# A change to a kernel

A Trainium2 kernel in Tile. Each change is traced through the code before it is run; then its result is given, and at the end why.

## The inputs

From the reference program:

~~~python
kernel_name = 'mk_gnn_preln_d1_gnn_r8_e85c33'
_drawn_inputs = setup_inputs
def setup_inputs(seed: int=0):
    np.random.seed(seed)
    _w = jnp.asarray
    def _rec_inputs():
        import jax
        import jax.numpy as jnp
        _gk = jax.random.key(seed)
        x = -6.415e-05 + 1 * jax.random.normal(jax.random.fold_in(_gk, 1), (1250, 1024), jnp.float32)
        src = jax.random.randint(jax.random.fold_in(_gk, 2), (20000,), 0, 1250, jnp.int32)
        dst = jax.random.randint(jax.random.fold_in(_gk, 3), (20000,), 0, 1250, jnp.int32)
        _o = jnp.argsort(dst, stable=True)
        src = src[_o]
        dst = dst[_o]
        edge_type_8 = jax.random.randint(jax.random.fold_in(_gk, 12), (20000,), 0, 8, jnp.int32)
        return (x, src, dst, edge_type_8)
    x, src, dst, edge_type_8 = _rec_inputs()
    def _L0_gnn_setup():
        import jax, jax.numpy as jnp
        import numpy as np
        N, D, R, E = (1250, 1024, 8, 10000)
        def _rgcn(x, edge_index, edge_type, weight, root, bias):
            src, dst = (edge_index[0], edge_index[1])
            msgs = x[src]
            out = x @ root + bias
            n = x.shape[0]
            for r in range(weight.shape[0]):
                mask = (edge_type == r).astype(x.dtype)
                sums = jax.ops.segment_sum(msgs * mask[:, None], dst, num_segments=n)
                cnt = jax.ops.segment_sum(mask, dst, num_segments=n)
                mean = sums / jnp.maximum(cnt, 1.0)[:, None]
                out = out + mean @ weight[r]
            return out
        key = jax.random.key(seed)
        ks = jax.random.split(key, 8)
        s = 1.0 / np.sqrt(D)
        x = jax.random.normal(ks[0], (N, D), dtype=jnp.float32)
        edge_index = jax.random.randint(ks[1], (2, E), 0, N, dtype=jnp.int64)
        edge_type = jax.random.randint(ks[2], (E,), 0, R, dtype=jnp.int64)
        weight = jax.random.normal(ks[3], (R, D, D), dtype=jnp.float32) * s
        root = jax.random.normal(ks[4], (D, D), dtype=jnp.float32) * s
        bias = jnp.zeros((D,), dtype=jnp.float32)
        w_gate = jax.random.normal(ks[5], (2 * D, D), dtype=jnp.float32) * (1.0 / np.sqrt(2 * D))
        b_gate = jnp.zeros((D,), dtype=jnp.float32)
        return {'x': x, 'edge_index': edge_index, 'edge_type': edge_type, 'weight': weight, 'root': root, 'bias': bias, 'w_gate': w_gate, 'b_gate': b_gate}
    _L0_gnn_all = _L0_gnn_setup()
    _L0_gnn_in = {k: v for k, v in _L0_gnn_all.items() if k in ('weight', 'root', 'bias', 'w_gate', 'b_gate')}
    del _L0_gnn_all
    return {'x': x, 'src': src, 'dst': dst, 'edge_type_8': edge_type_8, 'L0_gnn_weight': _L0_gnn_in['weight'], 'L0_gnn_root': _L0_gnn_in['root'], 'L0_gnn_bias': _L0_gnn_in['bias'], 'L0_gnn_w_gate': _L0_gnn_in['w_gate'], 'L0_gnn_b_gate': _L0_gnn_in['b_gate']}
def setup_inputs(seed=0):
    import zlib
    import numpy as np
    out = dict(_drawn_inputs(seed))
    spreads = {'L0_gnn_bias': (0.0, 0.1), 'L0_gnn_b_gate': (0.0, 0.1)}
    factors = {}
    for name, (base, spread) in spreads.items():
        noise = np.random.default_rng([zlib.crc32(name.encode()), seed]).standard_normal(out[name].shape)
        drawn = base * np.exp(spread * noise) if base else spread * noise
        out[name] = jnp.asarray(drawn.astype(out[name].dtype))
    for name, factor in factors.items():
        out[name] = (out[name] * factor).astype(out[name].dtype)
    return out
~~~

## The kernel

This version passes the check below. Parts that the changes do not touch are left out, as marked.

~~~python
from contextlib import ExitStack
from itertools import zip_longest
import concourse.bass as bass
import concourse.tile as tile
from concourse import mybir
from concourse.masks import make_identity
from concourse._compat import with_exitstack
# ... lines 8 to 13 stand in the diff
EPS = 1e-5
@with_exitstack
def tile_rgcn_highway(
    ctx: ExitStack,
    tc: tile.TileContext,
    x: bass.AP,
    src: bass.AP,
    dst: bass.AP,
    etype: bass.AP,
    weight: bass.AP,
    root: bass.AP,
    bias: bass.AP,
    w_gate: bass.AP,
    b_gate: bass.AP,
    out: bass.AP,
):
    nc = tc.nc
    eng = mybir.EngineType
    ctx.enter_context(tc.manual_schedule(
        engines={eng.PE, eng.DVE, eng.Activation, eng.Pool, eng.SP}))
    P = 128
    N, D = x.shape
    R = weight.shape[0]
    E = src.shape[0]
    KC = D // P
    KQ = KC // 2
    Q = D // 2
    H = Q // 2
    ND = -(-N // P)
    NP = ND // 2
    NCH = -(-E // P)
    EL = E - (NCH - 1) * P
    G = 2
    R0 = (0, 5, R)
    K = ((28, 14, 13, 12, 11, 10, 9, 8, 7, 6), (20, 10, 8, 7, 7, 6, 5, 5, 4, 3))
    EARLY = 3
    SLOTS = max(max(k) for k in K)
    MORE = 4
    KEYS = ND * P
    NHI = G * ND
    FAR = 1 << 20
    CG = 4
    AT = 4
    GOT = 5
    UB = 4
    LATE = 4
    IDLE = 12
    A11, A12, A22, S1, S2, S3, S4 = range(7)
    A21 = S3
    no_wait = mybir.DependencyQuery.ANY_SYNC
    def nrows(d):
        return min(P, N - d * P)
    def block(d):
        return slice(d * P, d * P + nrows(d))
    def nedges(c):
        return P if c < NCH - 1 else EL
    const = ctx.enter_context(tc.tile_pool(name="const", bufs=1))
    keep = ctx.enter_context(tc.tile_pool(name="keep", bufs=1))
    wpool = ctx.enter_context(tc.tile_pool(name="wpool", bufs=1))
    rows = ctx.enter_context(tc.tile_pool(name="rows", bufs=4))
    dram = ctx.enter_context(tc.tile_pool(name="dram", bufs=1, space=bass.MemoryType.DRAM))
    psum = ctx.enter_context(tc.tile_pool(name="psum", bufs=1, space=bass.MemoryType.PSUM))
    h_dram = dram.tile([N, D], F32, name="h_dram")
    u_dram = [dram.tile([N, D], F32, name=f"u_dram{g}") for g in range(G - 1)]
    hr_dram = dram.tile([N, D], F32, name="hr_dram")
    z_dram = dram.tile([N, D], F32, name="z_dram")
    xh_dram = dram.tile([N, D], F32, name="xh_dram")
    last_dram = dram.tile([N, D], F32, name="last_dram")
    keys_dram = dram.tile([NCH * P], I32, name="keys_dram")
    los_dram = dram.tile([NCH * P], I32, name="los_dram")
    y = [dram.tile([(R0[g + 1] - R0[g]) * N, D], F32, name=f"y{g}") for g in range(G)]
    table = dram.tile([G * KEYS * SLOTS, 1], I32, name="table")
    table_more = dram.tile([G * KEYS * MORE, 1], I32, name="table_more")
    edges_dram = dram.tile([3, P, NCH], F32, name="edges_dram")
    val_dram = dram.tile([G, KEYS], F32, name="val_dram")
    node_dram = [dram.tile([KEYS, 1], I32, name=f"node_dram{g}") for g in range(G)]
    def bank():
        return psum.tile([P, 512], F32, name="ps", bufs=4)
    def lead():
        return psum.tile([P, 512], F32, name="ps_b", bufs=2)
    wbuf = [wpool.tile([P, KQ, Q], F32, name=f"w{i}") for i in range(9)]
    class Factors:
        def __init__(self, w, old=None):
            self.w, self.old = w, old
        def load(self, i, j, to, queue=None, k=slice(0, KQ)):
# ... lines 99 to 103 left out
        def load_first(self, k=slice(0, KQ)):
# ... lines 105 to 116 left out
            self.of = {A11: p["b11"], A12: p["b21"], S4: p["b22"], S1: p["t1"], S2: p["t2"],
                       S3: p["t3"], A22: p["t4"]}
# ... lines 119 to 137 left out
    class Second:
        def __init__(self, f, i):
# ... lines 140 to 149 left out
            self.a11, self.a12, self.a21, self.a22 = [
                h_op[i + o][:, A12, k:k + 2] for o in (0, 1) for k in (0, 2)]
# ... lines 152 to 155 left out
        def left(self):
            nc.vector.tensor_add(self.s1, self.a21, self.a22)
            nc.vector.tensor_sub(self.s2, self.s1, self.a11)
# ... lines 159 to 165 left out
        def first(self):
            self.b, self.c = [bank()[:, :H] for _ in range(2)]
            self.add(self.b, self.a11, self.b11, True)
            nc.scalar.copy(self.p1_p6[:, :H], self.b)
            self.add(self.c, self.s1, self.t1, True)
            nc.scalar.copy(self.p5, self.c)
        def sixth(self):
            self.add(self.b, self.s2, self.t2)
            nc.scalar.copy(self.p1_p6[:, H:], self.b)
            self.add(self.c, self.s4, self.b22)
        def seventh(self):
            self.add(self.b, self.s3, self.t3)
            nc.scalar.copy(self.p7, self.b)
# ... lines 179 to 193 left out
    class Third:
        def __init__(self, f, i, room):
# ... lines 196 to 198 left out
            self.a11, self.a12, self.a21, self.a22 = [
                h_op[i + o][:, S4, k:k + 2] for o in (0, 1) for k in (0, 2)]
# ... lines 201 to 204 left out
            nc.vector.tensor_sub(self.s2, self.s1, self.a11)
            nc.vector.tensor_sub(self.t2, self.b22, self.t1)
        def next_sums(self):
            nc.vector.tensor_sub(self.s1, self.a11, self.a21)
            nc.vector.tensor_sub(self.t1, self.b22, self.b12)
            nc.vector.tensor_sub(self.s2, self.a12, self.s2)
            nc.vector.tensor_sub(self.t2, self.b21, self.t2)
        def hold(self):
            self.c0 = psum.tile([P, CG, P], F32, name="ps_n", bufs=1).rearrange("p c k -> p (c k)")
            return self.c0
        def second(self, c):
            Second.add(self, c[:, :H], self.a12, self.b21)
        def first(self, p):
            self.b = psum.tile([P, CG, P], F32, name="ps_q", bufs=1).rearrange(
                "p c k -> p (c k)")[:, :H]
            self.c = bank()[:, :H]
            self.p = p
            Second.add(self, self.b, self.a11, self.b11, True)
            nc.scalar.copy(self.p[:, :H], self.b)
            Second.add(self, self.c, self.s1, self.t1, True)
            Second.add(self, self.b, self.s2, self.t2)
            nc.scalar.copy(self.p[:, H:], self.b)
        def last(self, c):
            Second.add(self, self.b, self.s1, self.t1)
            Second.add(self, self.c0[:, H:], self.s2, self.b22)
            Second.add(self, c[:, :H], self.a22, self.t2)
        def first_to(self, to):
            nc.vector.tensor_add(to, to, self.p)
            nc.vector.tensor_add(to[:, H:], to[:, H:], self.c)
        def fifth_to(self, to):
            nc.vector.tensor_add(to[:, H:], to[:, H:], self.c)
        def last_to(self, to, to1, c):
            nc.vector.tensor_add(to, to, self.c0)
            nc.vector.tensor_add(to1, to1, c)
            nc.vector.tensor_add(to1.rearrange("p (a n) -> p a n", a=2),
                                 to1.rearrange("p (a n) -> p a n", a=2),
                                 self.b[:, None, :].to_broadcast([P, 2, H]))
    class First:
        def __init__(self, f, i, room, p5):
            b = f.place["b11"]
            self.b11, self.b12, self.b21, self.b22 = [
                b[:, k:k + 2, c:c + H] for k in (0, 2) for c in (0, H)]
            self.a11, self.a12, self.a21, self.a22 = [
                h_op[i + o][:, A11, k:k + 2] for o in (0, 1) for k in (0, 2)]
            self.t1, self.t2, self.s1, self.s2 = room
            self.p5 = p5
        def sums(self):
            Third.sums(self)
        def next_sums(self):
            Third.next_sums(self)
        def early(self):
            self.to0 = lead()
            self.x, y = bank()[:, :H], bank()[:, :H]
            Second.add(self, self.x, self.a11, self.b11, True)
            nc.scalar.copy(self.to0[:, :H], self.x)
            Second.add(self, y, self.s1, self.t1, True)
            nc.scalar.copy(self.p5, y)
            Second.add(self, self.to0[:, :H], self.a12, self.b21)
            Second.add(self, self.x, self.s2, self.t2)
            nc.vector.tensor_add(self.to0[:, H:], self.x, self.p5)
        def late(self):
            self.to1 = lead()
            Second.add(self, self.x, self.s1, self.t1)
            nc.scalar.copy(self.to1.rearrange("p (a n) -> p a n", a=2),
                           self.x[:, None, :].to_broadcast([P, 2, H]))
            Second.add(self, self.to0[:, H:], self.s2, self.b22)
            Second.add(self, self.to1[:, :H], self.a22, self.t2)
            return self.to0
        def fifth_to(self):
            nc.vector.tensor_add(self.to1[:, H:], self.to1[:, H:], self.p5)
    def transposed(aop, part, of, n, relu=False):
        for half, to in enumerate(((A11, A12), (A21, A22))[part]):
            p = bank().rearrange("p (k f) -> p k f", k=KQ)
            for i in range(KQ):
                k = KQ * half + i
                nc.tensor.transpose(p[:, i, :n], of[:n, k * P:(k + 1) * P], ident[:n, :n])
            to_n, p_n = aop[:, to, :, :n], p[:, :, :n]
            if half and relu:
                nc.vector.tensor_scalar_max(to_n, p_n, 0.0)
            elif half:
# ... lines 285 to 290 stand in the diff
        for k in parts:
            to, add, a, b = ((S1, True, A21, A22), (S2, False, S1, A11), (S4, False, A12, S2),
                             (S3, False, A11, A21))[k]
            (nc.vector.tensor_add if add else nc.vector.tensor_sub)(aop[:, to], aop[:, a],
                                                                     aop[:, b])
    def product(aop, w, to, between=lambda j: None, last=None, pieces=1, whole=True,
                fill=None, second=None, third=None, inner=None, first=None, early=None, own=(),
                aside=None, head=False, lone=False):
        c11, c12 = to[0][:, :Q], to[0][:, Q:]
        c21, c22 = to[1][:, :Q], to[1][:, Q:]
        step = [0]
        def add(b, i, fresh=False, at=slice(0, Q), ks=range(KQ)):
            for k in ks:
                nc.tensor.matmul(b[:, at], aop[:, i, k, :], w.of[i][:, k, at],
                                 start=(fresh and k == 0), stop=(k == KQ - 1),
                                 skip_group_check=True)
        def done():
            between(step[0])
            step[0] += 1
        def filled(name):
            if fill and name in fill and fill[name]():
                done()
        def p3():
            add(c, S4)
            if third:
                third(c)
            else:
                nc.vector.tensor_add(c12, c12, c)
            done()
            filled("third")
        def p7():
            d = c21 if third is None else aside()
            add(b, S3)
            nc.scalar.copy(d, b)
            nc.vector.tensor_add(c22, c if lone else c22, d)
            done()
            filled("seventh")
            return d
        def held(name):
            if name not in own:
                return bank()
            return psum.tile([P, CG, P], F32, name=name, bufs=1).rearrange("p c k -> p (c k)")
        def p2(a=None):
            if a is None:
                a = held("ps_q")
                add(a, A12, True)
            else:
                add(a, A12, ks=range(KQ // 2, KQ))
            nc.vector.tensor_add(c11, c11, a)
            done()
        def p1():
            if first is None:
                b = lead()
                add(b, A11, True)
            else:
                b = first.late() if head else first.to1
            nc.scalar.copy(c11, b)
            done()
            filled("first")
            return b
        def p5(c=None):
            if c is None:
                c = inner.hold() if inner and inner.holds else held("ps_n")
                add(c, S1, True)
            else:
                add(c, S1, ks=range(KQ // 2, KQ))
            if not lone:
                nc.scalar.copy(c22, c)
            done()
            filled("fifth")
            return c
        if first and head and early is None and "first" not in fill:
            c = inner.hold() if inner else bank()
            add(c, S1, True, ks=range(KQ // 2))
            b = p1()
            p5(c)
        elif first and head:
            c = p5()
            b = p1()
        else:
# ... lines 371 to 376 left out
        nc.scalar.copy(c12, b)
        done()
        filled("sixth")
        if lone:
            a = held("ps_q")
            add(a, A12, True, ks=range(KQ // 2))
            p7()
            p2(a)
        elif whole and not third:
# ... lines 386 to 389 left out
        else:
# ... lines 391 to 401 left out
            elif not early and not head:
# ... lines 403 to 405 left out
        if lone:
            add(b, A22)
            nc.scalar.copy(c21, b)
            done()
            p3()
        elif pieces == 1:
            add(b, A22)
            if last:
                last(b, 0)
            else:
                nc.scalar.copy(c21, b)
        else:
            for j in reversed(range(pieces)):
                at = slice(j * Q // pieces, (j + 1) * Q // pieces)
                b = bank()
                add(b, A22, True, at)
# ... lines 422 to 445 left out
    def step(s, i, between=lambda j: None, second=None):
        two = paired(s, i)
        if (s, i) == (NM - 2, NP - 1):
            t = [h_op[k][:, S2:S3 + 1].rearrange("p a k f -> p (a k f)") for k in (2, 3)]
# ... lines 450 to 466 left out
        def beside(j):
# ... lines 468 to 473 left out
            if two and i % 2 == 0 and j == 3:
                waiting_first[s, i].fifth_to()
                if i == 0:
                    waiting[0][0].left()
# ... lines 478 to 486 left out
            if two and (i, j) == (1, 6):
                Second(fac[s], 2).left()
# ... lines 489 to 493 left out
            if i == NP - 1:
                if j == 0:
                    new.load_b22()
                elif j == 1:
                    new.make_t1()
                elif j == 3:
                    new.load_b21()
                elif j == 4:
                    new.make_t2()
                elif j == 5 and not coming:
                    new.make_t3()
                elif j == 6 and coming:
# ... lines 506 to 522 left out
        if two:
# ... lines 524 to 539 left out
            elif i == 1:
# ... lines 541 to 551 left out
            elif i == 2 and q:
# ... lines 553 to 556 left out
            elif i == 2:
# ... lines 558 to 561 left out
            elif q:
# ... lines 563 to 571 left out
        product(h_op[i], fac[s], t, between=beside, whole=not two, fill=fill, second=second,
# ... lines 573 to 575 left out
        for part in range(2):
# ... lines 577 to 596 left out
    h_op = [keep.tile([P, 7, KQ, P], F32, name=f"h_op{i}") for i in range(NP)]
    def rows_of(to, of, at, op=OP.bypass):
        nc.gpsimd.indirect_dma_start(
            out=to, out_offset=None, in_=of,
            in_offset=bass.IndirectOffsetOnAxis(ap=at, axis=0), compute_op=op)
    def to_rows(of, frm, at, group):
        nc.gpsimd.memset(apart, 0.0)
        ins = nc.gpsimd.indirect_dma_start(
            out=of, out_offset=bass.IndirectOffsetOnAxis(ap=at, axis=0), in_=frm, in_offset=None)
        tc.declare_no_dep(ins.ins, query=no_wait, group=group, reason="rows differ")
        tc.add_to_no_dep_group(group, ins.ins)
    def slot_rows(g, of, to):
        for d in range(ND):
            rows_of(to[:, d, :], of, node_key[:, g, d:d + 1])
# ... lines 611 to 654 left out
    room = [keep.tile([P, 2, n], F32, name=f"inner{k}") for k, n in enumerate((H, H, P, P))]
    p5_room = keep.tile([P, H], F32, name="inner4")
    with ExitStack() as early:
# ... lines 658 to 660 left out
        def load_x(i, part, t=None, pieces=1):
# ... lines 662 to 669 left out
        def scratch(i, part):
            return h_op[i][:, 2 * part:2 * part + 2].rearrange("p a k f -> p (a k f)")
# ... lines 672 to 722 left out
        def factored(i, blocks):
            for part in range(2):
                transposed(h_op[i], part, blocks[part].ht, blocks[part].n)
# ... lines 726 to 735 left out
        x2 = [load_x(2, 0, h_op[2][:, S1:S2 + 1].rearrange("p a k f -> p (a k f)")), load_x(2, 1)]
# ... lines 737 to 741 left out
        for name, of, pad in (("dst", dst, G * KEYS), ("typ", etype, R), ("src", src, 0)):
            t = ix0.tile([P, 2, P], I32, name=f"e_{name}")
            nc.gpsimd.memset(t[:, 1, :], pad)
            nc.sync.dma_start(t[:, 0, :], of[:P * P].rearrange("(c p) -> c p", p=P))
            nc.sync.dma_start(t[:C2 - 1, 1, :],
                              of[P * P:(NCH - 1) * P].rearrange("(c p) -> c p", p=P))
            nc.sync.dma_start(t[C2 - 1:C2, 1, :EL], of[None, (NCH - 1) * P:])
# ... lines 749 to 758 left out
        transposed(h_op[0], 0, b0[0].ht, b0[0].n, True)
# ... lines 760 to 762 left out
        def second_block():
            transposed(h_op[0], 1, b0[1].ht, b0[1].n)
            fac[0].make_t1(slice(0, 2))
            left(h_op[0], (0,))
            fac[0].make_t1(slice(2, KQ))
            left(h_op[0], (1,))
            fac[0].make_t2(slice(0, 2))
            fac[0].make_t2(slice(2, KQ))
            left(h_op[0], (2, 3))
# ... lines 772 to 786 left out
        before = ix1.tile([P, P], F32, name="before")
# ... lines 788 to 791 left out
        def columns():
# ... lines 793 to 810 left out
            for to, of in ((keys_dram, key_i), (los_dram, lo_i)):
                nc.sync.dma_start(to[:P * P].rearrange("(c p) -> c p", p=P), of[:, 0, :])
                nc.sync.dma_start(to[P * P:].rearrange("(c p) -> c p", p=P), of[:C2, 1, :])
# ... lines 814 to 825 left out
            for of, to in ((key, key_col), (row, row_col)):
                p = bank()
                nc.tensor.transpose(p[:, :P], of[:, 0, :], ident)
                nc.tensor.transpose(p[:, P:P + C2], of[:C2, 1, :], ident[:C2, :C2])
# ... lines 830 to 848 left out
        def slots(ix):
# ... lines 850 to 889 left out
            def load_keys(j):
                c0, m = j * CG, len(chunks(j))
                for name, of, bufs in (("k_bc", keys_dram, 5), ("l_bc", los_dram, 3)):
                    t = now.setdefault(j, {})[name] = ix.tile([P, CG, P], I32, name=name,
                                                              bufs=bufs)
                    nc.sync.dma_start(t[:, :m, :].rearrange("p c e -> p (c e)"),
                                      of[None, c0 * P:(c0 + m) * P].to_broadcast([P, m * P]))
# ... lines 897 to 900 left out
            def as_bf16(j):
                s_b = now[j]["s_b"] = ix.tile([P, CG, 2, NHI], BF16, name="s_b", bufs=3)
                for to, k, n in parts_seen(j):
                    if n:
                        nc.scalar.copy(s_b[:, to:to + n, 0], seen[:, k:k + n])
# ... lines 906 to 932 left out
            def place(j):
                cs, o = chunks(j), now.pop(j)
# ... lines 935 to 937 left out
                for i, c in enumerate(cs):
# ... lines 939 to 964 left out
            for j in range(ng + 3):
                for f, of in ((one_hots, j), (load_keys, j + 1), (as_bf16, j - 2),
# ... lines 967 to 971 left out
                    elif 0 <= of < ng:
                        f(of)
# ... lines 974 to 1005 left out
        def norms():
# ... lines 1007 to 1015 left out
            left(h_op[1])
# ... lines 1017 to 1033 left out
            left(h_op[2])
# ... lines 1035 to 1044 left out
            left(h_op[3])
# ... lines 1046 to 1050 left out
            for part in range(2):
# ... lines 1052 to 1061 left out
                transposed(h_op[4], part, b.ht, b.n)
                b.with_x()
                yield
            left(h_op[4])
            first_part.close()
        def index():
# ... lines 1068 to 1071 left out
            for k, t in enumerate((key_col, row_col.bitcast(F32), rank)):
# ... lines 1073 to 1084 left out
    with ExitStack() as edges_part:
# ... lines 1086 to 1090 left out
        def got():
            t = gpool.tile([P, D], F32, name="got")
            if fresh[0]:
                nc.gpsimd.memset(t, 0.0)
                fresh[0] -= 1
            return t
        def weights(g):
            t_w = got()[:, :ND * SLOTS].rearrange("p (d k) -> p d k", k=SLOTS)
            yield from slot_weights(g, idx[:, g], w_of[:, g], t_w, drc)
        def counts(g):
            t = got()
# ... lines 1102 to 1107 left out
        def add_slot(u, g, d, k, at, w):
            n = nrows(d)
            t = got()
# ... lines 1111 to 1116 left out
        us = {}
# ... lines 1118 to 1127 left out
        def edges(g, blocks, to, late=0, more={}):
# ... lines 1129 to 1131 left out
            reads = [max(-1, starts[b] - (9 if d in more else 5),
                         leaves[b - UB] if b >= UB else -1) for b, d in enumerate(blocks)]
            u, then = {}, {}
            for t in range(-1, leaves[-1] + 4):
                for b, d in enumerate(blocks):
# ... lines 1137 to 1139 left out
                for b, d in enumerate(blocks):
# ... lines 1141 to 1144 left out
                for b, d in enumerate(blocks):
# ... lines 1146 to 1167 left out
        def passes_needed():
            far_k = got()[:, :NHI]
# ... lines 1170 to 1186 left out
        def largest(of, to):
            p = bank()
            nc.tensor.transpose(p[:1, :P], of, ident)
# ... lines 1190 to 1221 left out
        class Passes:
            def __init__(self):
                scratch, edges_of = got(), got()
# ... lines 1225 to 1230 left out
                for k, t in enumerate((self.key_col, row_col, self.done)):
# ... lines 1232 to 1295 left out
                                skip_runtime_bounds_check_because="no more passes than edges")
        with tc.If(passes > 0):
            def further(g, d, ks, at, w):
                n = nrows(d)
                u = upool.tile([P, D], F32, name="u")
                rows_of(u[:n], u_dram[-1][:, :], node[:n, g, d:d + 1])
                for k in ks:
                    add_slot(u, g, d, k, at, w)
                nc.gpsimd.indirect_dma_start(
                    out=u_dram[-1][:, :],
                    out_offset=bass.IndirectOffsetOnAxis(ap=node[:n, g, d:d + 1], axis=0),
                    in_=u[:n], in_offset=None)
            for g in range(G):
                for d in range(ND):
                    if K[g][d] < SLOTS:
                        further(g, d, range(K[g][d], SLOTS), idx[:, g], w_of[:, g])
            p = Passes()
            with tc.For_i(0, passes, 1):
                p.to_table()
                for g in range(G):
                    slot_rows(g, more_rows, p.at)
                    for _ in slot_weights(g, p.at, p.w, p.t, drc):
                        pass
                    for d in range(ND):
                        further(g, d, range(MORE), p.at, p.w)
                p.next()
        LG = G - 1
        HELD = 4
        def to_last(d, u):
            n = nrows(d)
            nc.sync.dma_start(last_dram[d * P:d * P + n, :], u[:n])
        def add_hr(d, u):
            n = nrows(d)
            t = got()
            rows_of(t[:n], hr_dram[:, :], node[:n, LG, d:d + 1])
            us[d] = u
            return lambda: nc.vector.tensor_add(u[:n], u[:n], t[:n])
        def place_of(what, i, part):
            o = ("z", "d").index(what)
            if i % 2:
                w = fac[NM - 1].spare[o].rearrange("p k n -> p (k n)")
                return w[:, part * D:(part + 1) * D]
            return h_op[2 + o][:, 2 * part:2 * part + 2].rearrange("p a k f -> p (a k f)")
        def pair(i):
            return [(part, 2 * i + part, nrows(2 * i + part)) for part in range(2)]
        hs, xhs, adds, outs = {}, {}, [], []
        def scatter_outs():
            while outs:
                d, t = outs.pop(0)
                n = nrows(d)
                to_rows(out, t[:n], node[:n, LG, d:d + 1], "out")
        PIECES = ((2, Q), (4, H), (4, 0))
        piece_at = small.tile([P, len(PIECES)], I32, name="piece_at")
        for k, (m, o) in enumerate(PIECES):
            nc.vector.tensor_scalar(piece_at[:, k:k + 1], node[:, LG, ND - 1:], float(m),
                                    float(o * m // D), op0=OP.mult, op1=OP.add)
        def scatter_piece(o, t):
            m = dict((o, m) for m, o in PIECES)[o]
            k = PIECES.index((m, o))
            n = nrows(ND - 1)
            to_rows(out.rearrange("n (m c) -> (n m) c", m=m), t[:n, o:o + D // m],
                    piece_at[:n, k:k + 1], "out")
        def gate_bias(i):
            for part, d, n in pair(i):
                nc.sync.dma_start(place_of("z", i, part)[:n],
                                  b_gate[None, :].to_broadcast([n, D]))
        def gate_rows(i, j):
            if j == 2 and i + 1 < NP:
                gate_bias(i + 1)
            if j == 0:
                for part, d, n in pair(i):
                    xhs[part] = got()
                    rows_of(xhs[part][:n], xh_dram[:, :], node[:n, LG, d:d + 1])
            if j == (0 if i else 3):
                for part, d, n in pair(i):
                    rows_of(place_of("z", i, part)[:n], z_dram[:, :], node[:n, LG, d:d + 1],
                            OP.add)
            elif j == (2 if i else 5):
                for part, d, n in pair(i):
                    zt, dt = place_of("z", i, part), place_of("d", i, part)
# ... lines 1376 to 1394 stand in the diff
                    u = new_u(d)
                    nc.sync.dma_start(u[:n], last_dram[d * P:d * P + n, :])
                    adds.append(add_hr(d, u))
            elif j == 2:
                while adds:
                    adds.pop(0)()
        def with_hr(d):
            return 0 < d < HELD
        def first_hr(d, u):
            n = nrows(d)
            rows_of(u[:n], hr_dram[:, :], node[:n, LG, d:d + 1], OP.add)
        def keep_u(d, u):
            us[d] = u
        blocks = [*range(HELD, ND), *range(HELD)]
        last = edges(LG, blocks, lambda d, u: (keep_u if with_hr(d) else add_hr if d < HELD
                                               else to_last)(d, u), LATE,
                     {d: first_hr for d in blocks if with_hr(d)})
        next(last)
        between = spread(last, LATE + sum(K[LG]) + GOT + 4, 7 * ((NM - 2 - s) * NP + NP - i))
        while s < NM - 1:
            def beside_h(j):
                between(j)
                if (s, i, j) == (NM - 2, NP - 1, 4):
                    gate_bias(0)
                if (s, i) == (NM - 2, NP - 1):
                    gate_u(0, j)
            step(s, i, beside_h)
            s, i = next(steps, (NM, 0))
        for i in range(NP):
            t = [rows.tile([P, D], F32, name="row") for _ in range(2)]
            def finish(part, of, c0, more=None):
                d = 2 * i + part
                n = nrows(d)
                at = slice(c0, c0 + of.shape[-1])
                to = t[part][:n, at]
                if more is None:
                    nc.vector.tensor_mul(to, of[:n], place_of("d", i, part)[:n, at])
                    nc.vector.tensor_add(to, to, place_of("z", i, part)[:n, at])
                else:
                    nc.vector.tensor_mul(more[:n], of[:n], place_of("d", i, part)[:n, at])
                    nc.vector.tensor_add(to, to, more[:n])
            def beside_u(j):
                if i == 0 and j == 0:
                    fac[NM - 1].make_t4()
                gate_rows(i, j)
                if j == 1:
                    scatter_outs()
                if i + 2 < NP:
                    gate_load(i + 2, j)
                if j == (3 if i else 5):
                    finish(0, t[0][:, Q:], Q)
                if j == (4 if i else 5):
                    finish(1, t[1][:, Q:], Q)
                if j == 5:
                    finish(0, t[0][:, :Q], 0)
                    outs.append((2 * i, t[0]))
                if i + 1 < NP:
                    gate_u(i + 1, j)
            def beside_last(j):
                gate_rows(i, j)
                if j == 1:
                    scatter_outs()
                elif j == 3:
                    finish(0, t[0][:, :Q], 0)
                    finish(0, t[0][:, Q:], Q)
                elif j == 4:
                    finish(1, t[1][:, Q:], Q)
                    scatter_piece(Q, t[1])
                elif j == 5:
                    outs.append((2 * i, t[0]))
                    scatter_outs()
            def finish_last(of, c0, more=None):
                finish(1, of, c0, more)
                if more is not None:
                    scatter_piece(c0, t[1])
            if i < NP - 1:
                product(h_op[i % 2], fac[NM - 1], t, between=beside_u,
                        own=("ps_n", "ps_q"),
                        last=lambda *of: finish(1, *of))
                outs.append((2 * i + 1, t[1]))
            else:
                product(h_op[i % 2], fac[NM - 1], t, between=beside_last, last=finish_last,
                        own=("ps_n", "ps_q"),
                        pieces=2, second=lambda: None,
                        aside=lambda: got()[:, :Q],
                        third=lambda c: finish(0, c, Q, got()[:, :Q]))
# ... lines 1481 to 1498 left out
~~~

## The check

Each version is built for the chip and then run in the instruction-level simulator with its race detector on. The run must end, and the outputs must be finite and agree with the reference within bounds. A version can fail by a data race, a semaphore race, a deadlock, NaN or inf, wrong values, a read of memory that it has not written, or a refusal by the build. The simulator fills memory that was never written with NaN and refuses most reads of bytes that still belong to an earlier tile. Tile gives a tile its slot at its first write; tiles of one tag take their slots in the order in which the code first writes them, while other ready work may be reordered; a deadlock over slots is found when the kernel is built.

## Change 1, to the kernel above

~~~diff
--- before.py
+++ after.py
@@ -8,6 +8,7 @@
 F32 = mybir.dt.float32
 BF16 = mybir.dt.bfloat16
 I32 = mybir.dt.int32
+U16 = mybir.dt.uint16
 AF = mybir.ActivationFunctionType
 OP = mybir.AluOpType
 AX = mybir.AxisListType
@@ -285,6 +286,21 @@
                 nc.vector.tensor_copy(to_n, p_n)
             else:
                 nc.scalar.activation(to_n, p_n, AF.Relu if relu else AF.Copy)
+            if n < P:
+                nc.gpsimd.memset(aop[:, to, :, n:], 0.0)
+    def in_halves(of, n, to):
+        if n < P:
+            nc.gpsimd.memset(to[n // 32 * 32:], 0.0)
+        nc.scalar.copy(to.bitcast(U16)[:n].rearrange("p (h c) -> p h c", h=2),
+                       of.bitcast(U16)[:n].rearrange("p (c h) -> p h c", h=2))
+    def turned(of, to):
+        nc.sync.dma_start_transpose(to.bitcast(U16).rearrange("p (c r) -> p c r", r=P),
+                                    of.bitcast(U16))
+    def whole_again(aop, part, of, n):
+        of = of.bitcast(U16).rearrange("p (h a k r) -> p h a k r", h=2, a=2, r=P)
+        for a, to in enumerate(((A11, A12), (A21, A22))[part]):
+            nc.scalar.copy(aop[:, to].bitcast(U16).rearrange("p k (r h) -> p h k r", h=2)[..., :n],
+                           of[:, :, a, :, :n])
             if n < P:
                 nc.gpsimd.memset(aop[:, to, :, n:], 0.0)
     def left(aop, parts=range(4)):
@@ -1376,19 +1392,31 @@
                     nc.vector.tensor_mul(zt[:n], zt[:n], dt[:n])
                     nc.vector.tensor_add(zt[:n], zt[:n], xhs[part][:n])
         def gate_u(i, j):
-            if j == 2:
+            if j < 2 and i:
+                part, d, n = pair(i)[j]
+                nc.scalar.activation(place_of("d", i, part)[:n], us[d][:n], AF.Tanh)
+                halves = got()
+                in_halves(us[d], n, halves)
+                turned(halves, us[d])
+            elif j == 2:
                 for part, d, n in pair(i):
                     hs[part] = got()
                     rows_of(hs[part][:n], h_dram[:, :], node[:n, LG, d:d + 1])
-                    nc.scalar.activation(place_of("d", i, part)[:n], us[d][:n], AF.Tanh)
-            elif j == 3:
+                    if not i:
+                        nc.scalar.activation(place_of("d", i, part)[:n], us[d][:n], AF.Tanh)
+            elif j == 3 and not i:
                 for part, d, n in pair(i):
                     transposed(h_op[i % 2], part, us.pop(d), n)
                 left(h_op[i % 2])
-            elif j == 4:
+            elif i and j in (3, 4):
+                part, d, n = pair(i)[j - 3]
+                whole_again(h_op[i % 2], part, us.pop(d), n)
+            if j == 4:
                 for part, d, n in pair(i):
                     dt = place_of("d", i, part)
                     nc.vector.tensor_sub(dt[:n], dt[:n], hs[part][:n])
+                if i:
+                    left(h_op[i % 2])
         def gate_load(i, j):
             if j == 0:
                 for part, d, n in pair(i):
~~~

### Trace

1. The diff, hunk by hunk.
- Hunk 1 adds the dtype name `U16`.
- Hunk 2 adds three helpers. `in_halves` does a GpSimd memset of `to[n // 32 * 32:]` when n < P, then a ScalarE uint16 copy from `of` to `to`. `turned` is an SP-queue `dma_start_transpose`, SBUF to SBUF, 2-byte elements. `whole_again` does two ScalarE uint16 copies into `aop[:, to]` and a memset of the columns `n:`.
- Hunk 3 changes `gate_u` for i > 0. The Tanh moves from j == 2 to j = 0, 1. One more tile of tag `got` is taken per part. `us[d]` (tag `u`) is overwritten by the DMA. The PE transposes through `bank()` give way to `whole_again` at j = 3, 4. `left` moves to j == 4. No semaphores are written by hand.

2. Numbers. N = 1250, D = 1024, KC = 8, KQ = 4, ND = 10, NP = 5. `nrows(d)` is 128 for d = 0..8 and 98 for d = 9. `gate_u(0, j)` keeps the old path. `gate_u(i + 1, j)` is called from `beside_u` for i = 0..3, so the new path covers pairs 1..4, blocks d = 2..9.

3. Layout of `in_halves`. A row holds 1024 fp32, that is 2048 uint16, with index 2c + h. The source view "p (c h) -> p h c" has shape [n, 2, 1024] and step 2 on c. The destination view "p (h c) -> p h c" puts half h of column c at h·1024 + c. The shapes agree, and both operands start at the tile's first byte. Both are in SBUF, so the narrow-write rule for PSUM does not touch them.

4. Do the bits survive the ScalarE copy? The Trainium skill (ScalarE: Activation LUTs) states that the engine computes in fp32 internally. A uint16 value is at most 65535, below 2^24, so conversion to fp32 and back is exact. An fp32 NaN cannot arise from an integer read. The halves pass unchanged.

5. Layout of `turned`. The source is [128, 2048] uint16. The destination view is [128, 16, 128], "p (c r)". A transpose to that shape gives out[p, c, r] = in[r, c·128 + p], the reading that `whole_again` relies on; the builder's definition is not printed. Source column c·128 + p = h·1024 + col, so c = 8h + col // 128 and p = col % 128.

6. Layout of `whole_again`. "p (h a k r)" with h = 2, a = 2, r = 128 gives k = 2048 / 512 = 4. Then c = 8h + 4a + k and col = (4a + k)·128 + p. The old code used `k = KQ * half + i` and `of[:n, k * P:(k + 1) * P]`, the same column block with half = a. The destination `aop[:, to]` is [128, 4, 128] fp32, as uint16 [128, 4, 256], viewed "p k (r h) -> p h k r", so half h of row r lands at 2r + h, where step 3 took it from. Check with d = 9, part 1, a = 1, k = 3, p = 5: col = 901, written to `aop[5, A22, 3, r]` for r < 98; columns 98..127 are zeroed by the memset. Both operands have three free dims [2, 4, n]. The indices match the old transposed operand exactly.

7. Is the transposing DMA legal? The Trainium skill (DMA: Bandwidth & Descriptors) asks for an HWDGE queue, an SBUF destination, 2-byte elements, a partition count that is a multiple of 16 and 32-byte alignment. Here the queue is SP, the destination is `us[d]` in SBUF, the partition count is 128 and whole tiles are addressed. The dtype row names bf16 and fp16 as the 2-byte types and does not list uint16; uint16 meets the width, source and destination share it, so no cast is asked. The warning about two transposing streams needs two queues; all eight transposes are issued on `nc.sync`, one stream.

8. Who writes `halves` before the DMA reads all 128 rows? For d = 2..8 the copy writes [:128], the whole tile. For d = 9: 98 // 32 · 32 = 96, so the memset writes partitions 96..127 from a quadrant start, and the copy writes 0..97. All 128 are written under the new tile's name. Partitions 96 and 97 are written twice, by GpSimd then ScalarE, on one tile, and Tile orders that write after write. For d = 9 the copy reads only `of[:98]`, so unwritten rows of `u` are not read. The DMA then writes all of `us[9]` before `whole_again` reads it.

9. Is `us[d]` complete at j = 0 and 1, two steps earlier than before? Pair i + 2 is loaded by `gate_load(i + 2, j)`: at j == 0 `add_hr` sets `us[d] = u`, at j == 2 the adds are traced. Trip i = 0 loads pair 2 (d = 4, 5), used by `gate_u(2, ·)` in trip 1. Trip 2 loads pair 4 (d = 8, 9), used in trip 3. Pair 1 (d = 2, 3) has `with_hr` true and is kept by `keep_u` from `edges`, which `between` drives over the earlier `while` loop; `spread` is left out. `keep_u` is not called from the last loop's printed lines, so the earlier j changes nothing for it.

10. Overwrite of `us[d]`. Its readers are the Tanh and the `in_halves` copy, both traced before `turned`, so Tile makes the DMA wait for both. After it only `whole_again` reads it, with `us.pop(d)`. The Tanh of the true u precedes the scramble.

11. Does the earlier Tanh clobber a live "d" place? Places alternate by `i % 2`. In trip i the Tanh writes the place of pair i + 1, last read by `finish` of pair i − 1 in trip i − 1, including `last=lambda *of: finish(1, *of)`, all traced earlier. In trip 0 the place of pair 1 is `fac[NM - 1].spare[1]`. `make_t4()` is traced at j == 0 ahead of `gate_u(1, 0)`, so any read it makes of that buffer comes first; its body is left out. The `tensor_sub` on dt at j == 4 follows both Tanh and the `hs` gathers at j == 2.

12. `h_op[(i + 1) % 2]`. Trip i multiplies from `h_op[i % 2]`; the other one was finished in trip i − 1. Part 0 writes A11, A12 at j = 3; part 1 writes A21 (= S3), A22 at j = 4; `left` follows at j == 4 after `whole_again` in the same call. It reads A21 in S1 before S3 overwrites it at k = 3. The order holds.

13. Slots of tag `got`. The pool's `bufs` line is left out; GOT = 5 is the printed constant. Trip 1: j = 0 takes two `xhs`, two `t` of `add_hr`, and halves 0, five tiles. At j = 1 halves 1 needs a slot: halves 0 frees once its DMA has read it, and that DMA waits on ScalarE work traced at j = 0. At j = 2 the `xhs` and `t` tiles are consumed before the two `hs` are traced. Trip 0: `xhs` stay until j = 5; with two `t` and halves 0 that is five, halves 1 reuses the freed slot, and at j = 2 the adds free both `t` for `hs`. Every slot wait points at earlier-traced work, so the manual order has no cycle. Tag `u` is released one step later for part 1, still within the same trip.

14. Weighing. No unordered access, unwritten read, index error or slot cycle follows from the printed lines. The removed PE transposes drop waits on `bank()`. The riskiest new access is `dma_start_transpose` reading all 128 partitions of `halves` for d = 9, closed by `nc.gpsimd.memset(to[n // 32 * 32:], 0.0)`. The remaining doubt is the builder's treatment of a uint16 transpose to a three-dimensional destination. The forecast is a pass.

Verdict before the run: it passes the check (chance of passing: 77 in 100).

### Result

The version passed the check.

## Why change 1 passed

A near version read memory that it had not written, or went out of bounds:

~~~text
RuntimeError: Attempt to read data for sbuf tensor got_11356 (id: 1462) accessed memory that's potentially conflicting with
  - got_11268 (line 1106, id: 1455)
~~~

From that version to this one:

~~~diff
--- before.py
+++ after.py
@@ -290,4 +290,6 @@
                 nc.gpsimd.memset(aop[:, to, :, n:], 0.0)
     def in_halves(of, n, to):
+        if n < P:
+            nc.gpsimd.memset(to[n // 32 * 32:], 0.0)
         nc.scalar.copy(to.bitcast(U16)[:n].rearrange("p (h c) -> p h c", h=2),
                        of.bitcast(U16)[:n].rearrange("p (c h) -> p h c", h=2))
~~~

The riskiest access is the transposing DMA in `turned`, whose source `of.bitcast(U16)` has no row slice: it reads all 128 partitions of `halves`, a fresh tile of tag `got`. For blocks d = 2..8 `nrows(d)` is 128 and the ScalarE copy in `in_halves` fills the tile. For d = 9 it is 1250 − 9·128 = 98, and the copy writes only `[:n]`, partitions 0..97. The line `nc.gpsimd.memset(to[n // 32 * 32:], 0.0)` writes partitions 96..127, so every byte is written under the new tile's name before the DMA reads it.

The deciding rule is the check's: most reads of bytes that still belong to an earlier tile are refused. The near version lacks exactly that memset, which leaves partitions 98..127, 30 of them, as the slot's earlier owner left them. Its message names a read of `got_11356` conflicting with `got_11268`; the first is likely `halves` of block 9 and the reader likely the DMA, since the message names no instruction.

Those rows become r = 98..127 after the transpose, and `whole_again` copies only `:n`, so they would likely never reach the output on a chip (not run). The pass settles nothing about a uint16 transpose on a chip; the Trainium skill (DMA: Bandwidth & Descriptors) names bf16 and fp16 for it.

The trace in hindsight. Step 8 decided it: 98 // 32 · 32 = 96, memset on 96..127, copy on 0..97. Step 9 miscounts: the first read of `us[d]`, the Tanh, moves from j == 2 to j = 0 for part 0 and to j = 1 for part 1, that is two steps and one step earlier, not two for both; its conclusion stands. Step 12 names trip i − 1 as the last user of the other `h_op`, which does not fit trip 0, where the earlier use of `h_op[1]` lies in the `while` loop of `step` calls; that use is also traced earlier. Step 5 rested on the unprinted definition of `dma_start_transpose`. Step 9 rested on the left-out `spread` and `edges`, step 11 on the left-out body of `make_t4`, and step 13 on taking `GOT = 5` as the pool's slot count. The result settles, for the build and the simulator only, that the uint16 transpose to a three-dimensional destination is accepted with the layout of step 5, that the ScalarE uint16 copies keep the values within bounds, and that tag `got` has no slot cycle.

To carry over. When a transposing DMA reads a whole pool tile that its producer fills only for `[:n]` rows, work out n for the last, short block and find the line that writes the remaining partitions under that tile's name before the read.
